# A change to a kernel

A Trainium2 kernel in raw Bass for eight cores. Each change is traced through the code before it is run; then its result is given, and at the end why.

## The inputs

From the reference program:

~~~python
kernel_name = 'mk_seq_postln_d1_jaxref_1024_330853'
def setup_inputs(seed: int = 0):
    np.random.seed(seed)
    _w = jnp.asarray
    def _L0_attn_setup():
        import jax, jax.numpy as jnp
        import numpy as np
        B, N, D_MODEL, H = (4, 2048, 1024, 16)
        key = jax.random.key(seed)
        k1, k2, k3 = jax.random.split(key, 3)
        x = jax.random.normal(k1, (B, N, D_MODEL), dtype=jnp.float32)
        Wqkv = jax.random.normal(k2, (3 * D_MODEL, D_MODEL), dtype=jnp.float32) * 0.02
        bqkv = jnp.zeros((3 * D_MODEL,), dtype=jnp.float32)
        Wo = jax.random.normal(k3, (D_MODEL, D_MODEL), dtype=jnp.float32) * 0.02
        bo = jnp.zeros((D_MODEL,), dtype=jnp.float32)
        return {'x': x, 'Wqkv': Wqkv, 'bqkv': bqkv, 'Wo': Wo, 'bo': bo}
    _L0_attn_in = _L0_attn_setup()
    def _L0_ffn_setup():
        import jax, jax.numpy as jnp
        import numpy as np
        H = 1024
        DFF = 4096
        E_ROUTED = 7
        TOP_K = 2
        def _swiglu(flat, gate_w, up_w, down_w):
            g = flat @ gate_w.T
            up = flat @ up_w.T
            return jax.nn.silu(g) * up @ down_w.T
        key = jax.random.key(seed)
        ks = jax.random.split(key, 8)
        s = 0.02
        return {'x': jax.random.normal(ks[0], (4, 2048, H), jnp.float32), 'shared_up': jax.random.normal(ks[1], (DFF, H), jnp.float32) * s, 'shared_gate': jax.random.normal(ks[2], (DFF, H), jnp.float32) * s, 'shared_down': jax.random.normal(ks[3], (H, DFF), jnp.float32) * s, 'routed_up': jax.random.normal(ks[4], (E_ROUTED, DFF, H), jnp.float32) * s, 'routed_gate': jax.random.normal(ks[5], (E_ROUTED, DFF, H), jnp.float32) * s, 'routed_down': jax.random.normal(ks[6], (E_ROUTED, H, DFF), jnp.float32) * s, 'router_w': jax.random.normal(ks[7], (E_ROUTED, H), jnp.float32) * 0.02}
    _L0_ffn_in = _L0_ffn_setup()
    _d = {
        "L0_attn_x": _L0_attn_in["x"],
        "L0_attn_Wqkv": _L0_attn_in["Wqkv"],
        "L0_attn_bqkv": _L0_attn_in["bqkv"],
        "L0_attn_Wo": _L0_attn_in["Wo"],
        "L0_attn_bo": _L0_attn_in["bo"],
        "L0_ffn_shared_up": _L0_ffn_in["shared_up"],
        "L0_ffn_shared_gate": _L0_ffn_in["shared_gate"],
        "L0_ffn_shared_down": _L0_ffn_in["shared_down"],
        "L0_ffn_routed_up": _L0_ffn_in["routed_up"],
        "L0_ffn_routed_gate": _L0_ffn_in["routed_gate"],
        "L0_ffn_routed_down": _L0_ffn_in["routed_down"],
        "L0_ffn_router_w": _L0_ffn_in["router_w"],
    }
    _x0 = _d["L0_attn_x"]
    _d["L0_attn_x"] = jax.random.normal(jax.random.fold_in(jax.random.key(seed), 1), (4, 4096, 1024), dtype=_x0.dtype)
    del _x0
    return _d
~~~

## The kernel

This version passes the check below. Parts that the changes do not touch are left out, as marked.

~~~python
import numpy as np
import concourse.bass as bass
import concourse.mybir as mybir
from concourse.bass_utils import run_bass_kernel_spmd
F32 = mybir.dt.float32
BF16 = mybir.dt.bfloat16
I32 = mybir.dt.int32
AF = mybir.ActivationFunctionType
ALU = mybir.AluOpType
AX = mybir.AxisListType
B, N, D = 4, 4096, 1024
DFF, NEXP = 4096, 7
TOK = 2048
KC = 8
PAIRS = 8
KT = 32
QCN, QW = 4, 512
NT = 16
FQN = 8
TCN = 4
TILES = (2 * TOK + NEXP * 255) // 256
NCH = 16
CHF = 256
# ... lines 24 to 32 stand in the diff
    bk_c = nc.dram_tensor("bk_c", [128, 8], F32, kind="ExternalInput").ap()
    bo_row = nc.dram_tensor("bo_row", [1, D], F32, kind="ExternalInput").ap()
    bv_row = nc.dram_tensor("bv_row", [1, D], F32, kind="ExternalInput").ap()
    ident32 = nc.dram_tensor("ident32", [128, 128], F32, kind="ExternalInput").ap()
    upper = nc.dram_tensor("upper", [128, 128], F32, kind="ExternalInput").ap()
    grid = nc.dram_tensor("grid", [128, 80], F32, kind="ExternalInput").ap()
    sgt = nc.dram_tensor("sgt", [128, KC, DFF], F32, kind="ExternalInput").ap()
    sut = nc.dram_tensor("sut", [128, KC, DFF], F32, kind="ExternalInput").ap()
    sdt = nc.dram_tensor("sdt", [128, 32, D], F32, kind="ExternalInput").ap()
# ... lines 42 to 66 stand in the diff
    bst = al("bst", [128, 2, 12], F32)
    mv = al("mv", [128, NT, 2], F32)
    lnv = al("lnv", [128, NT], F32)
    rstd = al("rstd", [128, NT], F32)
# ... lines 71 to 76 left out
    adr_i = al("adr_i", [128, 2, NT], I32)
    list_s = al("list_s", [128, BLK], I32)
    widx = al("widx", [128, TILES * NCH], I32)
    esm = al("esm", [128, 4, 8], F32)
# ... lines 81 to 87 stand in the diff
    xgT = al("xgT", [128, 2, KC, 256], BF16)
    s1r = al("s1r", [128, 2, 2, 256], BF16)
    hr = al("hr", [128, 2, 2, 256], BF16)
    y0 = nc.sbuf_base
    ystage = al("ystage", [128, 2, 2, D], F32)
# ... lines 93 to 110 left out
    acc = al("acc", [128, NT, D], F32)
# ... lines 112 to 114 left out
    wo_s = al("wo_s", [128, KC, D], BF16)
    b0 = nc.sbuf_base
    wg, wu, wd = [], [], []
    for i in range(2):
        wg.append(al(f"wg{i}", [128, KC, 512], BF16))
        wu.append(al(f"wu{i}", [128, KC, 512], BF16))
        wd.append(al(f"wd{i}", [128, 4, D], BF16))
    x1T = al("x1T", [128, KC, TOK], BF16)
    a_end = nc.sbuf_base
    assert a_end - a0 == RING * 2 * ROW and a_end <= nc.sbuf_top, (a_end, nc.sbuf_top)
    nc.sbuf_base = a0
    ring = [al(f"ring{i}", [128, ROW], BF16) for i in range(RING)]
    nc.sbuf_base = a0
# ... lines 128 to 169 stand in the diff
    bn_set, ln_set = sem("bn_set"), sem("ln_set")
    x1b_set, xt_done, x1T_set, lg_done = (
        sem("x1b_set"), sem("xt_done"), sem("x1T_set"), sem("lg_done"))
    rt_step, prb_set, rank_done, sort_step = sem("rt_step"), sem("prb_set"), sem("rank_done"), sem("sort_step")
    zero_set, list_out, list_in = sem("zero_set"), sem("list_out"), sem("list_in")
    wg_in, wu_in, wd_in = ([sem(f"{n}{i}") for i in range(2)] for n in ("wg_in", "wu_in", "wd_in"))
    g_done, u_done, silu_set, h_set = sem("g_done"), sem("u_done"), sem("silu_set"), sem("h_set")
    o_done, o_added = sem("o_done"), sem("o_added")
    ring_in = [sem(f"ring_in{i}") for i in range(RING)]
    xg_in, ck_done = sem("xg_in"), sem("ck_done")
    yt_done, yv_set, ya_set = sem("yt_done"), sem("yv_set"), sem("ya_set")
    y_out = [sem("y_out0"), sem("y_out1")]
    yg_in = [sem(f"yg_in{i}") for i in range(3)]
# ... lines 183 to 280 stand in the diff
                    t.wait_ge(z_set, 2 * (i - 1))
                for half in range(2):
                    for kc in range(KC):
                        mm = t.matmul(pb[2 * (i % 2) + half][:], attnT[:, kc, i * 128:(i + 1) * 128],
                                      wo_s[:, kc, half * 512:(half + 1) * 512],
                                      start=(kc == 0), stop=(kc == KC - 1))
                    mm.then_inc(y_done, 1)
            if 2 <= i < NT + 2:
# ... lines 289 to 292 left out
                for kc in range(KC):
                    mm = t.transpose(pbh[4 + j % 2][:, kc * 128:(kc + 1) * 128],
                                     x1b[:, j % 2, kc * 128:(kc + 1) * 128], idbf[:])
                mm.then_inc(xt_done, 1)
            if i >= 3:
                j = i - 3
                t.wait_ge(x1T_set, j + 1)
                for kc in range(KC):
                    mm = t.matmul(pb[6][:, j * 8:j * 8 + 7], x1T[:, kc, j * 128:(j + 1) * 128], rw_s[:, kc, 0:7],
                                  start=(kc == 0), stop=(kc == KC - 1))
                mm.then_inc(lg_done, 1)
        def shared_down(u):
# ... lines 305 to 307 left out
            for o in range(8):
                ts, half = o // 2, o % 2
# ... lines 310 to 313 left out
                for fsub in range(4):
                    mm = t.matmul(pb[4 + o % 4][:], hbuf[:, u % 2, fsub, ts * 128:(ts + 1) * 128],
                                  wd[par][:, fsub, half * 512:(half + 1) * 512],
                                  start=(fsub == 0), stop=(fsub == 3))
                mm.then_inc(o_done, 1)
        for u in range(SH_UNITS):
# ... lines 320 to 325 left out
            for fsub in range(4):
# ... lines 327 to 329 left out
                for kc in range(KC):
                    mm = t.matmul(pb[i % 2][:], wg[par][:, kc, fsub * 128:(fsub + 1) * 128],
                                  x1T[:, kc, tc * 512:(tc + 1) * 512], start=(kc == 0), stop=(kc == KC - 1))
                mm.then_inc(g_done, 1)
                for kc in range(KC):
                    mm = t.matmul(pb[2 + i % 2][:], wu[par][:, kc, fsub * 128:(fsub + 1) * 128],
                                  x1T[:, kc, tc * 512:(tc + 1) * 512], start=(kc == 0), stop=(kc == KC - 1))
                mm.then_inc(u_done, 1)
# ... lines 338 to 345 left out
        def gathered_transpose(tl):
# ... lines 347 to 349 left out
            for sub in range(2):
                for kc in range(KC):
                    mm = t.transpose(pbh[2 * sub + s % 2][:, kc * 128:(kc + 1) * 128],
                                     xg[:, sub, kc * 128:(kc + 1) * 128], idbf[:])
                mm.then_inc(g_done if sub == 0 else u_done, 1)
        def routed_down(k):
# ... lines 356 to 363 left out
            for fb in range(2):
                for sub in range(2):
                    for half in range(2):
                        mm = t.matmul(pb[4 + 2 * sub + half][:], hr[:, k % 2, fb, sub * 128:(sub + 1) * 128],
                                      ring[k % RING][:, 2 * KC * CHF + fb * D + half * 512:2 * KC * CHF + fb * D + half * 512 + 512],
                                      start=(c == 0 and fb == 0), stop=(c == NCH - 1 and fb == 1))
                        if c == NCH - 1 and fb == 1 and half == 1:
                            mm.then_inc(yt_done if sub == 0 else ck_done, 1)
            if c < NCH - 1:
                mm.then_inc(ck_done, 1)
        gathered_transpose(0)
        for k in range(NCK):
# ... lines 376 to 379 left out
            t.wait_ge(ring_in[k % RING], 16 * (k // RING + 1))
# ... lines 381 to 383 left out
            for part in range(2):
                for fb in range(2):
                    for kc in range(KC):
                        w0 = (part * KC + kc) * CHF + fb * 128
                        mm = t.matmul(pb[2 * part + s % 2][:, fb * 256:(fb + 1) * 256],
                                      ring[k % RING][:, w0:w0 + 128], xgT[:, tl % 2, kc, :],
                                      start=(kc == 0), stop=(kc == KC - 1))
                mm.then_inc(g_done if part == 0 else u_done, 1)
            if k > 0:
                routed_down(k - 1)
# ... lines 394 to 454 stand in the diff
                            op0=ALU.subtract, op1=ALU.mult).then_inc(x1_set, 1)
        def evict_x1T(j):
            v.wait_ge(xt_done, j + 1)
            v.tensor_copy(out=x1T[:, :, j * 128:(j + 1) * 128],
                          in_=pbh[4 + j % 2][:].rearrange("p (a b) -> p a b", a=KC)).then_inc(x1T_set, 1)
        for i in range(NT + 3):
            if i < NT:
                v.wait_ge(res_set, i + 1)
                for half in range(2):
                    v.wait_ge(y_done, 2 * i + half + 1)
                    v.tensor_tensor(out=acc[:, i, half * 512:(half + 1) * 512],
                                    in0=acc[:, i, half * 512:(half + 1) * 512],
                                    in1=pb[2 * (i % 2) + half][:], op=ALU.add).then_inc(z_set, 1)
# ... lines 468 to 471 left out
                v.bn_stats(out=bst[:, i % 2, 6:12], in_=acc[:, i, 512:1024]).then_inc(bn_set, 1)
# ... lines 473 to 489 left out
        v.reduce_max(out=vec(0), in_=L, axis=AX.X).then_inc(rt_step, 1)
# ... lines 491 to 493 left out
        v.reduce_sum(out=vec(1), in_=P, axis=AX.X).then_inc(rt_step, 1)
        v.wait_ge(rt_step, 4)
        v.reciprocal(out=vec(2), in_=vec(1)).then_inc(rt_step, 1)
        v.wait_ge(rt_step, 5)
        v.tensor_tensor(out=P, in0=P, in1=vecb(2), op=ALU.mult).then_inc(rt_step, 1)
        v.wait_ge(rt_step, 6)
        v.reduce_max(out=vec(3), in_=P, axis=AX.X).then_inc(rt_step, 1)
# ... lines 501 to 503 left out
        v.scalar_tensor_tensor(out=T1, in0=T1, scalar=-64.0, in1=iota64, op0=ALU.mult, op1=ALU.add).then_inc(sort_step, 1)
        v.wait_ge(sort_step, 2)
        v.tensor_reduce(out=vec(4), in_=T1, axis=AX.X, op=ALU.min).then_inc(sort_step, 1)
# ... lines 507 to 509 left out
        v.scalar_tensor_tensor(out=T2, in0=O1, scalar=-2.0, in1=P, op0=ALU.mult, op1=ALU.add).then_inc(rt_step, 1)
        v.wait_ge(rt_step, 9)
        v.reduce_max(out=vec(5), in_=T2, axis=AX.X).then_inc(rt_step, 1)
# ... lines 513 to 515 left out
        v.scalar_tensor_tensor(out=T1, in0=T1, scalar=-64.0, in1=iota64, op0=ALU.mult, op1=ALU.add).then_inc(sort_step, 1)
        v.wait_ge(sort_step, 5)
        v.tensor_reduce(out=vec(6), in_=T1, axis=AX.X, op=ALU.min).then_inc(sort_step, 1)
# ... lines 519 to 523 left out
        v.tensor_tensor(out=mbf[:].rearrange("p (a b) -> p a b", b=8)[:, :, 0:7], in0=O1, in1=O2,
                        op=ALU.add).then_inc(rt_step, 1)
# ... lines 526 to 528 left out
        v.reciprocal(out=vec(8), in_=vec(7)).then_inc(sort_step, 1)
# ... lines 530 to 589 left out
        def shared_add(u):
            tc = u % TCN
            for o in range(8):
                ts, half = o // 2, o % 2
# ... lines 594 to 598 left out
                dst = acc[:, tc * 4 + ts, half * 512:(half + 1) * 512]
                v.tensor_tensor(out=dst, in0=dst, in1=pb[4 + o % 4][:], op=ALU.add).then_inc(o_added, 1)
        for u in range(SH_UNITS):
            for fsub in range(4):
# ... lines 603 to 607 left out
                v.tensor_tensor(out=hbuf[:, u % 2, fsub, :], in0=s1b[:, fsub, :], in1=pb[2 + i % 2][:],
                                op=ALU.mult).then_inc(h_set, 1)
# ... lines 610 to 614 left out
        def evict_gathered(tl):
            s = gather_step(tl)
            v.wait_ge(g_done, s + 1)
            if tl >= 2:
                v.wait_ge(u_done, chunk_step((tl - 1) * NCH - 1) + 1)
# ... lines 620 to 623 left out
        def evict_tile(tl):
# ... lines 625 to 629 left out
            for half in range(2):
                v.tensor_copy(out=ystage[:, tl % 2, 0, half * 512:(half + 1) * 512],
                              in_=pb[4 + half][:]).then_inc(yv_set, 1)
        evict_gathered(0)
        for k in range(NCK):
# ... lines 635 to 642 left out
            v.tensor_tensor(out=hr[:, k % 2].rearrange("p a b -> p (a b)"),
                            in0=s1r[:, k % 2].rearrange("p a b -> p (a b)"), in1=pb[2 + s % 2][:],
                            op=ALU.mult).then_inc(h_set, 1)
# ... lines 646 to 648 left out
        def finish(i):
# ... lines 650 to 652 left out
            v.tensor_scalar(out=outb[:, i % 3, :], in0=acc[:, i, :], scalar1=mv[:, i, 0:1], scalar2=rstd[:, i:i + 1],
                            op0=ALU.subtract, op1=ALU.mult).then_inc(fo_set, 1)
        for i in range(NT):
            v.wait_ge(yg_in[i % 3], 32 * (i // 3 + 1))
            v.scalar_tensor_tensor(out=acc[:, i, :], in0=yg[:, i % 3, 0, :], scalar=vecs[:, 9, i:i + 1],
                                   in1=acc[:, i, :], op0=ALU.mult, op1=ALU.add).then_inc(f_set, 1)
            v.wait_ge(f_set, 2 * i + 1)
            v.scalar_tensor_tensor(out=acc[:, i, :], in0=yg[:, i % 3, 1, :], scalar=vecs[:, 10, i:i + 1],
                                   in1=acc[:, i, :], op0=ALU.mult, op1=ALU.add).then_inc(f_set, 1)
# ... lines 662 to 664 left out
            v.bn_stats(out=bst[:, i % 2, 0:6], in_=acc[:, i, 0:512])
            v.bn_stats(out=bst[:, i % 2, 6:12], in_=acc[:, i, 512:1024]).then_inc(fbn_set, 1)
            v.wait_ge(fbn_set, i + 1)
            v.bn_aggr(out=mv[:, i, :], in_=bst[:, i % 2, :]).then_inc(fst_set, 1)
            if i >= 1:
# ... lines 670 to 707 stand in the diff
                s.activation(out=lnv[:, i:i + 1], in_=mv[:, i, 1:2], func=AF.Ln, bias=eps_s[:]).then_inc(ln_set, 1)
                s.wait_ge(ln_set, i + 1)
                s.activation(out=rstd[:, i:i + 1], in_=lnv[:, i:i + 1], func=AF.Exp, scale=-0.5).then_inc(rstd_set, 1)
            if i >= 1:
# ... lines 712 to 716 left out
                s.copy(out=x1b[:, j % 2, :], in_=acc[:, j, :]).then_inc(x1b_set, 1)
        s.wait_ge(rt_step, 3)
        s.activation(out=prb[:, :, 0:7], in_=lgt[:, :, 0:7], func=AF.Exp).then_inc(prb_set, 1)
        for i in range(SH_STEPS):
# ... lines 721 to 723 left out
            s.activation(out=s1b[:, i % 4, :], in_=pb[i % 2][:], func=AF.Silu).then_inc(silu_set, 1)
        def evict_tile(tl):
            s.wait_ge(ck_done, (tl + 1) * NCH)
# ... lines 727 to 730 left out
            for half in range(2):
                s.copy(out=ystage[:, tl % 2, 1, half * 512:(half + 1) * 512],
                       in_=pb[6 + half][:]).then_inc(ya_set, 1)
        for k in range(NCK):
            tl, c = k // NCH, k % NCH
# ... lines 736 to 739 left out
            s.activation(out=s1r[:, k % 2].rearrange("p a b -> p (a b)"), in_=pb[st % 2][:],
# ... lines 741 to 744 left out
        for i in range(NT):
            s.wait_ge(fst_set, i + 1)
            s.activation(out=lnv[:, i:i + 1], in_=mv[:, i, 1:2], func=AF.Ln, bias=eps_s[:]).then_inc(fln_set, 1)
# ... lines 748 to 775 stand in the diff
            if fq >= 2:
                g.wait_ge(g_done, (fq - 1) * TCN * 4)
            g.dma_start(out=wg[par][:], in_=sgt[:, :, fs]).then_inc(wg_in[par], 16)
            if fq >= 2:
                g.wait_ge(u_done, (fq - 1) * TCN * 4)
            g.dma_start(out=wu[par][:], in_=sut[:, :, fs]).then_inc(wu_in[par], 16)
# ... lines 782 to 787 stand in the diff
                g.wait_ge(list_out, 16)
                g.wait_ge(rt_step, 25)
                for k in range(2):
                    for i in range(NT):
                        g.indirect_dma_start(out=slot_d, out_offset=bass.IndirectOffsetOnAxis(adr_i[:, k, i:i + 1], 0),
# ... lines 793 to 798 left out
        def gather_tokens(tl):
# ... lines 800 to 802 left out
                g.wait_ge(u_done, gather_step(tl - 1) + 1)
            for sub in range(2):
                g.indirect_dma_start(out=xg[:, sub, :], out_offset=None, in_=x1d,
# ... lines 806 to 811 stand in the diff
                g.wait_ge(o_done, (FQN - 1) * TCN * 8)
            elif k < RING:
# ... lines 814 to 820 stand in the diff
        for i in range(2):
            g.wait_ge(y_out[i], 32 * len(range(i, TILES, 2)))
        for i in range(NT):
            if i >= 3:
                g.wait_ge(f_set, 2 * (i - 2))
            for k in range(2):
# ... lines 827 to 862 stand in the diff
        for tl in range(TILES):
            y.wait_ge(yv_set, 2 * (tl + 1))
            y.dma_start(out=ybuf[tl * 256:tl * 256 + 128, :], in_=ystage[:, tl % 2, 0, :]).then_inc(y_out[tl % 2], 16)
# ... lines 866 to 879 left out
def _pack_inputs(L0_attn_x, L0_attn_Wqkv, L0_attn_bqkv, L0_attn_Wo, L0_attn_bo,
# ... lines 881 to 893 left out
    wqkv_t = np.empty((128, PAIRS, 3, KC, 128), f32)
# ... lines 895 to 898 left out
    bk = bqkv[k_rows]
# ... lines 900 to 902 left out
    bo_row = np.ascontiguousarray(bo.reshape(1, D))
    bv_row = np.ascontiguousarray(bv.reshape(1, D))
# ... lines 905 to 909 left out
    wtab = np.empty((NEXP, NCH, 128, ROW), f32)
    half = KC * CHF
    for part, w in enumerate((L0_ffn_routed_gate, L0_ffn_routed_up)):
# ... lines 913 to 916 left out
    wtab = wtab.reshape(NEXP * NCH * 128, ROW)
# ... lines 918 to 920 left out
    p = np.arange(128)[:, None]
    grid[:, 0:8] = np.arange(8)
    grid[:, 8:16] = np.arange(8) + 64
    grid[:, 16:24] = np.arange(8) * 256
    grid[:, 24:24 + TILES] = np.arange(TILES)
    grid[:, 46:46 + NCH] = np.arange(NCH) * 128 + p
    grid[:, 62:62 + NT] = np.arange(NT) * 128 + p
    shared = dict(wqkv_t=wqkv_t, wo_t=wo_t, bq_c=bq_c, bk_c=bk_c, bo_row=bo_row,
                  bv_row=bv_row, ident32=np.eye(128, dtype=f32),
                  upper=np.triu(np.ones((128, 128), f32), 1), grid=grid,
                  sgt=sgt, sut=sut, sdt=sdt, wtab=wtab, rw_t=rw_t)
    in_maps = []
# ... lines 933 to 943 stand in the diff
    nc = build_nc()
    res = run_bass_kernel_spmd(nc, in_maps, core_ids=list(range(8)))
    full = np.empty((B, N, D), np.float32)
    for c in range(8):
        full[c // 2, (c % 2) * TOK:(c % 2 + 1) * TOK] = res.results[c]["out"]
    return full
~~~

## The check

Each version is built for the chip and then run in the instruction-level simulator with its race detector on. The run must end, and the outputs must be finite and agree with the reference within bounds. A version can fail by a data race, a semaphore race, a deadlock, NaN or inf, wrong values, a read of memory that it has not written, or a refusal by the build. The simulator fills memory that was never written with NaN and refuses most reads of bytes that still belong to an earlier tile.

## Change 1, to the kernel above

~~~diff
--- before.py
+++ after.py
@@ -24,9 +24,28 @@
 ROW = 3 * KC * CHF
 RING = 8
 BLK = 2 * TILES
+ITER = PAIRS * QCN * KT
+ESN = 4
+CONVN = 4
+CONV_A = 14
+MAIN = [(kind, c) for c in range(8) for kind in (("V", "K", "Q") if c < 4 else ("V", "K"))]
+KQ = [m for m in MAIN if m[0] != "V"]
+GROUPS = []
+for m in MAIN:
+    GROUPS.append(m)
+    if m in KQ[2:]:
+        GROUPS.append(("B", KQ.index(m) - 2))
+GROUPS += [("B", 10), ("B", 11)]
+NG = len(GROUPS)
+PARTS = [(j, part) for j in range(NG) for part in range(1 if GROUPS[j][0] == "B" else 4)]
+def parts_before(i):
+    qc, kt = i // KT, i % KT
+    per = len(PARTS) // QCN
+    return per * qc + (min(per, 5 + (kt - 2) * (per - 5) // 22) if kt >= 2 else 0)
 def build_nc():
     nc = bass.Bass("TRN2", target_bir_lowering=False)
-    xkv = nc.dram_tensor("xkv", [N, D], F32, kind="ExternalInput").ap()
+    xt_in = nc.dram_tensor("xt_in", [128, 8, KC, 512], F32, kind="ExternalInput").ap()
+    xq = nc.dram_tensor("xq", [TOK, D], F32, kind="ExternalInput").ap()
     wqkv_t = nc.dram_tensor("wqkv_t", [128, PAIRS, 3, KC, 128], F32, kind="ExternalInput").ap()
     wo_t = nc.dram_tensor("wo_t", [128, KC * D], F32, kind="ExternalInput").ap()
     bq_c = nc.dram_tensor("bq_c", [128, 8], F32, kind="ExternalInput").ap()
@@ -42,25 +61,21 @@
     wtab = nc.dram_tensor("wtab", [NEXP * NCH * 128, ROW], F32, kind="ExternalInput").ap()
     rw_t = nc.dram_tensor("rw_t", [128, KC, 7], F32, kind="ExternalInput").ap()
     out = nc.dram_tensor("out", [TOK, D], F32, kind="ExternalOutput").ap()
-    rscr = nc.dram_tensor("rscr", [8, QW], F32, kind="Internal").ap()
+    wbf = nc.dram_tensor("wbf", [NEXP * NCH * 128, ROW], BF16, kind="Internal").ap()
     x1d = nc.dram_tensor("x1d", [TOK, D], BF16, kind="Internal").ap()
     slot_d = nc.dram_tensor("slot_d", [128 * BLK, 1], I32, kind="Internal").ap()
     ybuf = nc.dram_tensor("ybuf", [TILES * 256, D], F32, kind="Internal").ap()
     al = nc.alloc_sbuf_tensor
-    id32 = al("id32", [128, 128], F32)
     idbf = al("idbf", [128, 128], BF16)
     bq_s = al("bq_s", [128, 8], F32)
     bk_s = al("bk_s", [128, 8], F32)
-    ones_c = al("ones_c", [128, 1], BF16)
-    ones_r = al("ones_r", [1, 128], BF16)
     ones_m = al("ones_m", [128, 128], BF16)
     ones_f = al("ones_f", [128, 16], F32)
     upp_s = al("upp_s", [128, 128], BF16)
     grid_s = al("grid_s", [128, 80], F32)
     rw_s = al("rw_s", [128, KC, 8], BF16)
-    nm_s = al("nm_s", [128, 1], F32)
-    nm_r = al("nm_r", [1, 1], F32)
-    mh_s = al("mh_s", [1, 16], F32)
+    nm_s = al("nm_s", [128, 2], F32)
+    mh_s = al("mh_s", [128, 18], F32)
     eps_s = al("eps_s", [128, 1], F32)
     bob_s = al("bob_s", [128, D], F32)
     x1b = al("x1b", [128, 2, D], BF16)
@@ -81,7 +96,7 @@
     nc.sbuf_base = (nc.sbuf_base + 63) // 64 * 64
     r0 = nc.sbuf_base
     attnT = al("attnT", [128, PAIRS, TOK], BF16)
-    xT = al("xT", [128, 2, KC, TOK], BF16)
+    xT = al("xT", [128, 8, KC, 512], BF16)
     r0_end = nc.sbuf_base
     nc.sbuf_base = r0
     xg = al("xg", [128, 2, D], BF16)
@@ -128,42 +143,36 @@
     yg = al("yg", [128, 3, 2, D], F32)
     outb = al("outb", [128, 3, D], F32)
     nc.sbuf_base = b0
-    K_p = al("K_p", [128, N], BF16)
-    V_p = al("V_p", [128, KT, 130], BF16)
-    q_p = al("q_p", [128, TOK], BF16)
-    sq2 = al("sq2", [128, TOK], BF16)
+    K_p = al("K_p", [128, 2, N], BF16)
+    V_p = al("V_p", [128, 2, KT, 192], BF16)
+    q_p = al("q_p", [128, 2, TOK], BF16)
     wqkv_s = al("wqkv_s", [128, 2, 3, KC, 128], BF16)
-    es = al("es", [128, 2, 3, QW], BF16)
-    den_s = al("den_s", [128, QW], F32)
-    rcpb = al("rcpb", [128, 4, QW], F32)
-    xload = al("xload", [128, 2, D], BF16)
-    stg = al("stg", [128, QW], BF16)
-    bvr_s = al("bvr_s", [1, D], BF16)
+    es = al("es", [128, ESN, 1024], BF16)
+    sq = al("sq", [128, 4, QW], BF16)
+    avs = al("avs", [128, 2, QW], F32)
+    rcp = al("rcp", [128, QW], F32)
+    bvb_s = al("bvb_s", [128, D], BF16)
     assert nc.sbuf_base <= a_end
     pz = nc.psum_base
     pb = [nc.alloc_psum_tensor(f"pb{i}", [128, 512], F32) for i in range(8)]
     nc.psum_base = pz
     pbh = [nc.alloc_psum_tensor(f"pbh{i}", [128, 1024], BF16) for i in range(8)]
     nc.psum_base = pz
-    pTb = nc.alloc_psum_tensor("pTb", [128, 2048], BF16)
+    ps = [nc.alloc_psum_tensor(f"ps{i}", [128, 1024], F32) for i in range(2)]
     nc.psum_base = pz + 8
     g_iota, g_iota64, g_thr = 0, 8, 16
     g_tile, g_row, g_tok = 24, 46, 62
     sem = nc.alloc_semaphore
-    x_in = [sem("x_in0"), sem("x_in1")]
+    x_in = [sem(f"x_in{i}") for i in range(8)]
     const_in, constb_in, const_set = sem("const_in"), sem("constb_in"), sem("const_set")
-    tr_done, tr_copied = sem("tr_done"), sem("tr_copied")
+    bvb_in, bob_in = sem("bvb_in"), sem("bob_in")
     wqkv_in = [sem("wqkv_in0"), sem("wqkv_in1")]
-    k_done, k_copied = sem("k_done"), sem("k_copied")
-    v_done, v_copied = sem("v_done"), sem("v_copied")
-    q_done, q_copied = sem("q_done"), sem("q_copied")
-    sq_set, sqsum_done, mx_set = sem("sq_set"), sem("sqsum_done"), sem("mx_set")
+    proj_done, proj_copied, sq_set, mx_set = sem("proj_done"), sem("proj_copied"), sem("sq_set"), sem("mx_set")
     mx_step, ln_step, nm_set = sem("mx_step"), sem("ln_step"), sem("nm_set")
-    nm_out, nm_in = sem("nm_out"), sem("nm_in")
     s_done, exp_done, av_done = sem("s_done"), sem("exp_done"), sem("av_done")
-    rcp_set, rcp_out, rcp_in = sem("rcp_set"), sem("rcp_out"), sem("rcp_in")
-    attn_set, stg_out = sem("attn_set"), sem("stg_out")
+    avs_set, rcp_set, attn_set = sem("avs_set"), sem("rcp_set"), sem("attn_set")
     x1d_out = [sem("x1d_out0"), sem("x1d_out1")]
+    conv_out = [sem(f"conv_out{i}") for i in range(CONVN)]
     res_in, res_set = sem("res_in"), sem("res_set")
     y_done, z_set, st_set, rstd_set, x1_set = (
         sem("y_done"), sem("z_set"), sem("st_set"), sem("rstd_set"), sem("x1_set"))
@@ -183,98 +192,72 @@
     f_set, fst_set, fbn_set, fln_set, frs_set, fo_set = (
         sem("f_set"), sem("fst_set"), sem("fbn_set"), sem("fln_set"), sem("frs_set"), sem("fo_set"))
     store_out = [sem(f"store_out{i}") for i in range(3)]
-    NQK = QCN * KT * 2
     SH_UNITS = FQN * TCN
     SH_STEPS = SH_UNITS * 4
     NCK = TILES * NCH
-    def s_index(hp, qc, kc, h2):
-        return ((hp * QCN + qc) * KT + kc) * 2 + h2 + 1
     def chunk_step(k):
         t, c = k // NCH, k % NCH
         return SH_STEPS + 1 + 17 * t + c + (1 if c == NCH - 1 and t < TILES - 1 else 0)
     def gather_step(t):
         return SH_STEPS if t == 0 else SH_STEPS + 17 * t - 1
     def tensor_program(t):
-        t.wait_ge(const_in, 16 * 5)
-        t.wait_ge(constb_in, 16 * 5)
-        for n in range(256):
-            tt, kc = n // KC, n % KC
-            if kc == 0:
-                t.wait_ge(x_in[tt % 2], 16 * (tt // 2 + 1))
-            if n >= 2:
-                t.wait_ge(tr_copied, n - 1)
-            po = (n % 2) * 1024
-            t.transpose(pTb[:, po:po + 128], xload[:, tt % 2, kc * 128:(kc + 1) * 128],
-                        idbf[:]).then_inc(tr_done, 1)
+        def project(hp, j, part):
+            kind, c = GROUPS[j]
+            n = hp * NG + j
+            bank = pb[6 + n % 2]
+            if part == 0:
+                if n >= 2:
+                    t.wait_ge(proj_copied, n - 1)
+                if kind == "B":
+                    t.wait_ge(sq_set, hp * 12 + c + 1)
+                else:
+                    t.wait_ge(x_in[c], 16)
+            if kind == "B":
+                mm = t.matmul(bank[:], ones_m[:], sq[:, c % 4, :], start=True, stop=True)
+            elif kind == "V":
+                for kc in range(KC):
+                    mm = t.matmul(bank[:, part * 128:(part + 1) * 128], xT[:, c, kc, part * 128:(part + 1) * 128],
+                                  wqkv_s[:, hp % 2, 2, kc, :], start=(kc == 0), stop=(kc == KC - 1))
+            else:
+                for kc in (2 * part, 2 * part + 1):
+                    mm = t.matmul(bank[:], wqkv_s[:, hp % 2, 1 if kind == "K" else 0, kc, :], xT[:, c, kc, :],
+                                  start=(kc == 0), stop=(kc == KC - 1))
+            if kind == "B" or part == 3:
+                mm.then_inc(proj_done, 1)
         t.wait_ge(const_set, 1)
-        t.wait_ge(tr_copied, 256)
-        for hp in range(PAIRS):
-            wpar = hp % 2
-            t.wait_ge(wqkv_in[wpar], 16 * (hp // 2 + 1))
-            if hp > 0:
-                t.wait_ge(exp_done, hp * NQK)
-            for ncn in range(8):
-                bank = ncn % 2
-                if ncn >= 2:
-                    t.wait_ge(k_copied, hp * 8 + ncn - 1)
-                for kc in range(KC):
-                    mm = t.matmul(pb[bank][:], wqkv_s[:, wpar, 1, kc, :],
-                                  xT[:, ncn // 4, kc, (ncn % 4) * 512:(ncn % 4 + 1) * 512],
-                                  start=(kc == 0), stop=(kc == KC - 1))
-                mm.then_inc(k_done, 1)
-            for kt in range(KT):
-                bank = 2 + kt % 2
-                if kt >= 2:
-                    t.wait_ge(v_copied, hp * KT + kt - 1)
-                for kc in range(KC):
-                    t.matmul(pb[bank][:, 0:128], xT[:, kt // 16, kc, (kt % 16) * 128:(kt % 16 + 1) * 128],
-                             wqkv_s[:, wpar, 2, kc, :], start=(kc == 0), stop=False)
-                t.matmul(pb[bank][:, 0:128], ones_r[:], bvr_s[0:1, hp * 128:(hp + 1) * 128],
-                         start=False, stop=True).then_inc(v_done, 1)
-            if hp > 0:
-                t.wait_ge(attn_set, hp * 8)
-            for qc in range(QCN):
-                bank = 4 + qc % 2
-                if qc >= 2:
-                    t.wait_ge(q_copied, hp * 4 + qc - 1)
-                for kc in range(KC):
-                    mm = t.matmul(pb[bank][:], wqkv_s[:, wpar, 0, kc, :],
-                                  xT[:, 0, kc, qc * 512:(qc + 1) * 512],
-                                  start=(kc == 0), stop=(kc == KC - 1))
-                mm.then_inc(q_done, 1)
-            for ch in range(12):
-                mb = 6 + ch % 2
-                if ch % 4 == 0:
-                    t.wait_ge(sq_set, hp * 3 + ch // 4 + 1)
-                if ch >= 2:
-                    t.wait_ge(mx_set, hp * 12 + ch - 1)
-                t.matmul(pb[mb][0:1, :], ones_c[:], sq2[:, (ch % 4) * 512:(ch % 4 + 1) * 512],
-                         start=True, stop=True).then_inc(sqsum_done, 1)
-            t.wait_ge(k_copied, hp * 8 + 8)
-            t.wait_ge(v_copied, (hp + 1) * KT)
-            t.wait_ge(q_copied, hp * 4 + 4)
-            t.wait_ge(mx_set, hp * 12 + 12)
-            for qc in range(QCN):
-                if qc >= 2:
-                    t.wait_ge(attn_set, hp * 8 + 2 * (qc - 1))
-                for kc in range(KT + 2):
-                    for h2 in range(2):
-                        if kc < KT:
-                            hs = slice(h2 * 64, h2 * 64 + 64)
-                            if s_index(0, qc, kc, h2) > 4:
-                                t.wait_ge(exp_done, s_index(hp, qc, kc, h2) - 4)
-                            t.matmul(pb[2 * h2 + kc % 2][:], K_p[hs, kc * 128:(kc + 1) * 128],
-                                     q_p[hs, qc * 512:(qc + 1) * 512],
-                                     start=True, stop=True).then_inc(s_done, 1)
-                    if kc >= 2:
-                        ka = kc - 2
-                        for h2 in range(2):
-                            t.wait_ge(exp_done, s_index(hp, qc, ka, h2))
-                            t.matmul(pb[4 + (2 * qc + h2) % 4][0:65, :], V_p[:, ka, h2 * 65:h2 * 65 + 65],
-                                     es[:, h2, ka % 3, :], start=(ka == 0),
-                                     stop=(ka == KT - 1)).then_inc(av_done, 1)
+        t.wait_ge(wqkv_in[0], 16)
+        for j, part in PARTS:
+            project(0, j, part)
+        for it in range(ITER + 2):
+            hp, qc, kt = it // (QCN * KT), it // KT % QCN, it % KT
+            if it < ITER:
+                if qc == 0 and kt == 0:
+                    t.wait_ge(proj_copied, NG * (hp + 1))
+                if it >= 2:
+                    t.wait_ge(exp_done, it - 1)
+                for h2 in range(2):
+                    hs = slice(h2 * 64, h2 * 64 + 64)
+                    t.matmul(ps[it % 2][:, h2 * 512:(h2 + 1) * 512], K_p[hs, hp % 2, kt * 128:(kt + 1) * 128],
+                             q_p[hs, hp % 2, qc * 512:(qc + 1) * 512],
+                             start=True, stop=True).then_inc(s_done, 1)
+            if it >= 2:
+                ia = it - 2
+                ka, pa = ia % KT, ia // (QCN * KT) % 2
+                t.wait_ge(exp_done, ia + 1)
+                if ka == 0 and ia > 0:
+                    t.wait_ge(avs_set, 2 * (ia // KT))
+                t.matmul(pb[4][:], V_p[:, pa, ka, 0:128], es[:, ia % ESN, 0:512],
+                         start=(ka == 0), stop=(ka == KT - 1))
+                t.matmul(pb[5][:], V_p[:, pa, ka, 64:192], es[:, ia % ESN, 512:1024],
+                         start=(ka == 0), stop=(ka == KT - 1)).then_inc(av_done, 1)
+            if it < ITER and hp + 1 < PAIRS:
+                i = it % (QCN * KT)
+                if i == 0:
+                    t.wait_ge(wqkv_in[(hp + 1) % 2], 16 * ((hp + 1) // 2 + 1))
+                for j, part in PARTS[parts_before(i):parts_before(i + 1)]:
+                    project(hp + 1, j, part)
         t.wait_ge(attn_set, PAIRS * 8)
-        t.wait_ge(stg_out, 16 * PAIRS * QCN)
+        t.wait_ge(constb_in, 16 * 4)
         for i in range(NT + 3):
             if i < NT:
                 if i >= 2:
@@ -394,61 +377,84 @@
         routed_down(NCK - 1)
     def vector_program(v):
         v.memset(eps_s[:], 1e-5)
-        v.memset(ones_c[:], 1.0)
-        v.memset(ones_r[:], 1.0)
         v.memset(ones_m[:], 1.0)
         v.memset(ones_f[:], 1.0)
         v.memset(zero_i[:], 0).then_inc(zero_set, 1)
-        v.memset(V_p[:, :, 64:65], 1.0)
-        v.memset(V_p[:, :, 129:130], 1.0).then_inc(const_set, 1)
+        v.memset(V_p[:, :, :, 64:128], 1.0).then_inc(const_set, 1)
         v.wait_ge(const_set, 1)
-        v.wait_ge(const_in, 16 * 5)
+        v.wait_ge(const_in, 16 * 3)
+        v.wait_ge(bvb_in, 16)
         v.tensor_copy(out=tok_i[:], in_=grid_s[:, g_tok:g_tok + NT]).then_inc(zero_set, 1)
-        for hp in range(PAIRS):
-            for ncn in range(8):
-                v.wait_ge(k_done, hp * 8 + ncn + 1)
-                v.tensor_scalar(out=K_p[:, ncn * 512:(ncn + 1) * 512], in0=pb[ncn % 2][:],
-                                scalar1=bk_s[:, hp:hp + 1], scalar2=None, op0=ALU.add).then_inc(k_copied, 1)
-            if hp > 0:
-                v.wait_ge(av_done, hp * NQK)
-            for kt in range(KT):
-                v.wait_ge(v_done, hp * KT + kt + 1)
-                v.tensor_copy(out=bass.AP(V_p, kt * 130, [[KT * 130, 128], [65, 2], [1, 64]]),
-                              in_=pb[2 + kt % 2][:, 0:128]).then_inc(v_copied, 1)
-            for qc in range(QCN):
-                v.wait_ge(q_done, hp * 4 + qc + 1)
-                v.tensor_scalar(out=q_p[:, qc * 512:(qc + 1) * 512], in0=pb[4 + qc % 2][:],
-                                scalar1=bq_s[:, hp:hp + 1], scalar2=None, op0=ALU.add).then_inc(q_copied, 1)
-            for ch in range(12):
-                v.wait_ge(sqsum_done, hp * 12 + ch + 1)
-                v.reduce_max(out=mh_s[0:1, ch:ch + 1], in_=pb[6 + ch % 2][0:1, :], axis=AX.X).then_inc(mx_set, 1)
-            v.wait_ge(mx_set, hp * 12 + 12)
-            v.reduce_max(out=mh_s[0:1, 12:13], in_=mh_s[0:1, 0:4], axis=AX.X)
-            v.reduce_max(out=mh_s[0:1, 13:14], in_=mh_s[0:1, 4:12], axis=AX.X).then_inc(mx_step, 1)
-            v.wait_ge(mx_step, hp * 2 + 1)
-            v.tensor_tensor(out=mh_s[0:1, 14:15], in0=mh_s[0:1, 12:13], in1=mh_s[0:1, 13:14],
+        def evict_projection(hp, j):
+            kind, c = GROUPS[j]
+            n = hp * NG + j
+            bank = pb[6 + n % 2]
+            v.wait_ge(proj_done, n + 1)
+            if j == 0 and hp >= 2:
+                v.wait_ge(s_done, 2 * QCN * KT * (hp - 1))
+                v.wait_ge(av_done, QCN * KT * (hp - 1))
+            if kind == "V":
+                v.tensor_tensor(out=V_p[:, hp % 2, 4 * c:4 * c + 4, :].rearrange("p a (b d) -> p a b d", b=3)[:, :, 0:3:2, :],
+                                in0=bank[:].rearrange("p (a b d) -> p a b d", a=4, b=2),
+                                in1=bvb_s[:, hp * 128:(hp + 1) * 128].rearrange("p (b d) -> p b d", b=2)
+                                .unsqueeze(1).broadcast_to([128, 4, 2, 64]),
+                                op=ALU.add).then_inc(proj_copied, 1)
+            elif kind == "B":
+                if hp > 0:
+                    v.wait_ge(mx_step, 2 * hp)
+                bk, bc = KQ[c]
+                col = bc if bk == "Q" else 4 + bc
+                v.reduce_max(out=mh_s[:, col:col + 1], in_=bank[:], axis=AX.X).then_inc(proj_copied, 1)
+            else:
+                b = KQ.index((kind, c))
+                dst = (K_p if kind == "K" else q_p)[:, hp % 2, c * 512:(c + 1) * 512]
+                bias = (bk_s if kind == "K" else bq_s)[:, hp:hp + 1]
+                v.tensor_scalar(out=dst, in0=bank[:], scalar1=bias, scalar2=None, op0=ALU.add).then_inc(proj_copied, 1)
+                v.wait_ge(proj_copied, n + 1)
+                if hp * 12 + b >= 4:
+                    m = hp * 12 + b - 4
+                    v.wait_ge(proj_done, m // 12 * NG + GROUPS.index(("B", m % 12)) + 1)
+                v.tensor_tensor(out=sq[:, b % 4, :], in0=dst, in1=dst, op=ALU.mult).then_inc(sq_set, 1)
+        def bound(hp):
+            v.wait_ge(proj_copied, NG * (hp + 1))
+            v.reduce_max(out=mh_s[:, 12:13], in_=mh_s[:, 0:4], axis=AX.X)
+            v.reduce_max(out=mh_s[:, 13:14], in_=mh_s[:, 4:12], axis=AX.X).then_inc(mx_step, 1)
+            v.wait_ge(mx_step, 2 * hp + 1)
+            v.tensor_tensor(out=mh_s[:, 14:15], in0=mh_s[:, 12:13], in1=mh_s[:, 13:14],
                             op=ALU.mult).then_inc(mx_step, 1)
-            v.wait_ge(ln_step, hp * 2 + 2)
-            v.tensor_scalar(out=nm_r[:], in0=nm_r[:], scalar1=-0.125, scalar2=None,
+            v.wait_ge(ln_step, 2 * hp + 2)
+            if hp >= 2:
+                v.wait_ge(exp_done, QCN * KT * (hp - 1))
+            v.tensor_scalar(out=nm_s[:, hp % 2:hp % 2 + 1], in0=mh_s[:, 15:16], scalar1=-0.125, scalar2=None,
                             op0=ALU.mult).then_inc(nm_set, 1)
-            for qc in range(QCN):
-                for h2 in range(2):
-                    j = (hp * QCN + qc) * 2 + h2
-                    bank = pb[4 + (2 * qc + h2) % 4]
-                    rs = (2 * qc + h2) % 4
-                    v.wait_ge(av_done, s_index(hp, qc, KT - 1, h2))
-                    if j > 0:
-                        v.wait_ge(rcp_out, 16 * j)
-                    v.reciprocal(out=den_s[64:65, :], in_=bank[64:65, :]).then_inc(rcp_set, 1)
-                    v.wait_ge(rcp_in, 16 * (j + 1))
-                    if h2 == 0:
-                        v.tensor_tensor(out=attnT[0:64, hp, qc * 512:(qc + 1) * 512], in0=bank[0:64, :],
-                                        in1=rcpb[0:64, rs, :], op=ALU.mult).then_inc(attn_set, 1)
-                    else:
-                        if j > 1:
-                            v.wait_ge(stg_out, 16 * (hp * QCN + qc))
-                        v.tensor_tensor(out=stg[0:64, :], in0=bank[0:64, :], in1=rcpb[0:64, rs, :],
-                                        op=ALU.mult).then_inc(attn_set, 1)
+        def evict_attention(n):
+            hp, qs = n // QCN, slice(n % QCN * 512, n % QCN * 512 + 512)
+            v.wait_ge(av_done, KT * (n + 1))
+            if n > 0:
+                v.wait_ge(attn_set, 2 * n)
+            v.tensor_copy(out=avs[:, 0, :], in_=pb[4][:]).then_inc(avs_set, 1)
+            v.tensor_copy(out=avs[:, 1, :], in_=pb[5][:]).then_inc(avs_set, 1)
+            v.wait_ge(avs_set, 2 * n + 2)
+            v.reciprocal(out=rcp[0:64, :], in_=avs[64:128, 0, :])
+            v.reciprocal(out=rcp[64:128, :], in_=avs[0:64, 1, :]).then_inc(rcp_set, 1)
+            v.wait_ge(rcp_set, n + 1)
+            v.tensor_tensor(out=attnT[0:64, hp, qs], in0=avs[0:64, 0, :], in1=rcp[0:64, :],
+                            op=ALU.mult).then_inc(attn_set, 1)
+            v.tensor_tensor(out=attnT[64:128, hp, qs], in0=avs[64:128, 1, :], in1=rcp[64:128, :],
+                            op=ALU.mult).then_inc(attn_set, 1)
+        for j in range(NG):
+            evict_projection(0, j)
+        bound(0)
+        for it in range(ITER + 2):
+            hp, i = it // (QCN * KT), it % (QCN * KT)
+            if it >= 2 and (it - 1) % KT == 0:
+                evict_attention((it - 2) // KT)
+            if it < ITER and hp + 1 < PAIRS:
+                for j, part in PARTS[parts_before(i):parts_before(i + 1)]:
+                    if part == 3 or GROUPS[j][0] == "B":
+                        evict_projection(hp + 1, j)
+                if i == 122:
+                    bound(hp + 1)
         def normalise(i):
             v.wait_ge(rstd_set, i + 1)
             v.tensor_scalar(out=acc[:, i, :], in0=acc[:, i, :], scalar1=mv[:, i, 0:1], scalar2=rstd[:, i:i + 1],
@@ -670,38 +676,23 @@
                 finish(i - 1)
         finish(NT - 1)
     def scalar_program(s):
-        for n in range(256):
-            tt, kc = n // KC, n % KC
-            s.wait_ge(tr_done, n + 1)
-            s.copy(out=xT[:, tt // 16, kc, (tt % 16) * 128:(tt % 16 + 1) * 128],
-                   in_=pTb[:, (n % 2) * 1024:(n % 2) * 1024 + 128]).then_inc(tr_copied, 1)
-        for hp in range(PAIRS):
-            s.wait_ge(q_copied, hp * 4 + 4)
-            if hp > 0:
-                s.wait_ge(sqsum_done, hp * 12)
-            s.activation(out=sq2[:], in_=q_p[:], func=AF.Square).then_inc(sq_set, 1)
-            for half in range(2):
-                s.wait_ge(sqsum_done, hp * 12 + half * 4 + 4)
-                s.wait_ge(k_copied, hp * 8 + 8)
-                s.activation(out=sq2[:], in_=K_p[:, half * 2048:(half + 1) * 2048],
-                             func=AF.Square).then_inc(sq_set, 1)
-            s.wait_ge(mx_step, hp * 2 + 2)
-            s.activation(out=mh_s[0:1, 15:16], in_=mh_s[0:1, 14:15], func=AF.Ln).then_inc(ln_step, 1)
-            s.wait_ge(ln_step, hp * 2 + 1)
-            if hp > 0:
-                s.wait_ge(nm_out, 16 * hp)
-            s.activation(out=nm_r[:], in_=mh_s[0:1, 15:16], func=AF.Exp, scale=0.5).then_inc(ln_step, 1)
-            s.wait_ge(nm_in, 16 * (hp + 1))
-            for qc in range(QCN):
-                for kc in range(KT):
-                    for h2 in range(2):
-                        s.wait_ge(s_done, s_index(hp, qc, kc, h2))
-                        if kc >= 3:
-                            s.wait_ge(av_done, s_index(hp, qc, kc - 3, h2))
-                        elif hp * QCN + qc > 0:
-                            s.wait_ge(av_done, s_index(hp, qc - 1, (30, 31, 29)[kc], h2))
-                        s.activation(out=es[:, h2, kc % 3, :], in_=pb[2 * h2 + kc % 2][:], func=AF.Exp,
-                                     scale=0.125, bias=nm_s[:]).then_inc(exp_done, 1)
+        def bound_root(hp):
+            s.wait_ge(mx_step, 2 * hp + 2)
+            s.activation(out=mh_s[:, 15:16], in_=mh_s[:, 14:15], func=AF.Ln).then_inc(ln_step, 1)
+            s.wait_ge(ln_step, 2 * hp + 1)
+            s.activation(out=mh_s[:, 15:16], in_=mh_s[:, 15:16], func=AF.Exp, scale=0.5).then_inc(ln_step, 1)
+        bound_root(0)
+        for it in range(ITER):
+            hp, i = it // (QCN * KT), it % (QCN * KT)
+            if i == 0:
+                s.wait_ge(nm_set, hp + 1)
+            s.wait_ge(s_done, 2 * (it + 1))
+            if it >= ESN:
+                s.wait_ge(av_done, it - ESN + 1)
+            s.activation(out=es[:, it % ESN, :], in_=ps[it % 2][:], func=AF.Exp, scale=0.125,
+                         bias=nm_s[:, hp % 2:hp % 2 + 1]).then_inc(exp_done, 1)
+            if i == 124 and hp + 1 < PAIRS:
+                bound_root(hp + 1)
         for i in range(NT + 1):
             if i < NT:
                 s.wait_ge(st_set, i + 1)
@@ -748,28 +739,36 @@
             s.wait_ge(fln_set, i + 1)
             s.activation(out=rstd[:, i:i + 1], in_=lnv[:, i:i + 1], func=AF.Exp, scale=-0.5).then_inc(frs_set, 1)
     def gpsimd_program(g):
+        n_conv = NEXP * NCH
+        def convert(b0, b1):
+            for b in range(b0, b1):
+                if b >= CONVN:
+                    g.wait_ge(conv_out[b % CONVN], 16 * (b // CONVN))
+                g.dma_start(out=wbf[b * 128:(b + 1) * 128, :].rearrange("p (a b) -> p a b", b=2048),
+                            in_=wtab[b * 128:(b + 1) * 128, :].rearrange("p (a b) -> p a b", b=2048)
+                            ).then_inc(conv_out[b % CONVN], 16)
+        g.dma_start(out=wqkv_s[:, 0], in_=wqkv_t[:, 0, :, :, :]).then_inc(wqkv_in[0], 16)
+        for c in range(8):
+            g.dma_start(out=xT[:, c], in_=xt_in[:, c]).then_inc(x_in[c], 16)
+            if c == 0:
+                g.dma_start(out=bvb_s[:], in_=bass.AP(bv_row.tensor, 0, [[0, 128], [1, D]])).then_inc(bvb_in, 16)
+        g.dma_start(out=wqkv_s[:, 1], in_=wqkv_t[:, 1, :, :, :]).then_inc(wqkv_in[1], 16)
         g.dma_start(out=idbf[:], in_=ident32).then_inc(constb_in, 16)
         g.dma_start(out=upp_s[:], in_=upper).then_inc(constb_in, 16)
-        g.dma_start(out=bvr_s[:], in_=bv_row).then_inc(constb_in, 16)
         g.dma_start(out=rw_s[:, :, 0:7], in_=rw_t).then_inc(constb_in, 16)
         g.dma_start(out=wo_s[:].rearrange("p a b -> p (a b)"), in_=wo_t).then_inc(constb_in, 16)
-        for tt in range(32):
-            if tt >= 2:
-                g.wait_ge(tr_copied, 8 * (tt - 1))
-            g.dma_start(out=xload[:, tt % 2, :],
-                        in_=xkv[tt * 128:(tt + 1) * 128, :]).then_inc(x_in[tt % 2], 16)
-        for hp in range(PAIRS):
-            if hp >= 2:
-                g.wait_ge(q_done, 4 * (hp - 1))
+        for hp in range(2, PAIRS):
+            g.wait_ge(proj_done, NG * (hp - 1))
             g.dma_start(out=wqkv_s[:, hp % 2], in_=wqkv_t[:, hp, :, :, :]).then_inc(wqkv_in[hp % 2], 16)
-        g.wait_ge(q_done, 4 * PAIRS)
+            convert((hp - 2) * CONV_A, (hp - 1) * CONV_A)
+        g.wait_ge(proj_done, NG * PAIRS)
         for i in range(NT):
-            g.dma_start(out=acc[:, i, :], in_=xkv[i * 128:(i + 1) * 128, :]).then_inc(res_in, 16)
+            g.dma_start(out=acc[:, i, :], in_=xq[i * 128:(i + 1) * 128, :]).then_inc(res_in, 16)
+        g.wait_ge(bob_in, 16)
         for i in range(NT):
             g.wait_ge(res_in, 16 * NT)
             g.tensor_tensor(out=acc[:, i, :], in0=acc[:, i, :], in1=bob_s[:], op=ALU.add).then_inc(res_set, 1)
         g.wait_ge(attn_set, PAIRS * 8)
-        g.wait_ge(stg_out, 16 * PAIRS * QCN)
         for fq in range(FQN):
             par = fq % 2
             fs = slice(fq * 512, (fq + 1) * 512)
@@ -782,6 +781,7 @@
             if fq >= 2:
                 g.wait_ge(o_done, (fq - 1) * TCN * 8)
             g.dma_start(out=wd[par][:], in_=sdt[:, 4 * fq:4 * fq + 4, :]).then_inc(wd_in[par], 16)
+            convert(6 * CONV_A + fq * (n_conv - 6 * CONV_A) // FQN, 6 * CONV_A + (fq + 1) * (n_conv - 6 * CONV_A) // FQN)
             if fq == 1:
                 g.wait_ge(zero_set, 2)
                 g.dma_start(out=slot_d.rearrange("(p b) o -> p (b o)", p=128), in_=zero_i[:]).then_inc(list_out, 16)
@@ -806,6 +806,8 @@
                                      in_offset=bass.IndirectOffsetOnAxis(list_s[:, 2 * tl + sub:2 * tl + sub + 1], 0),
                                      ).then_inc(xg_in, 16)
         gather_tokens(0)
+        for i in range(CONVN):
+            g.wait_ge(conv_out[i], 16 * len(range(i, n_conv, CONVN)))
         for k in range(NCK):
             tl, c = k // NCH, k % NCH
             if k < 3:
@@ -814,7 +816,7 @@
                 g.wait_ge(o_done, SH_UNITS * 8)
             else:
                 g.wait_ge(ck_done, k - RING + 1)
-            g.indirect_dma_start(out=ring[k % RING][:], out_offset=None, in_=wtab,
+            g.indirect_dma_start(out=ring[k % RING][:], out_offset=None, in_=wbf,
                                  in_offset=bass.IndirectOffsetOnAxis(widx[:, k:k + 1], 0)).then_inc(ring_in[k % RING], 16)
             if c == 9 and tl < TILES - 1:
                 gather_tokens(tl + 1)
@@ -827,36 +829,10 @@
                 g.indirect_dma_start(out=yg[:, i % 3, k, :], out_offset=None, in_=ybuf,
                                      in_offset=bass.IndirectOffsetOnAxis(slot_i[:, k, i:i + 1], 0)).then_inc(yg_in[i % 3], 16)
     def sync_program(y):
-        y.dma_start(out=id32[:], in_=ident32).then_inc(const_in, 16)
         y.dma_start(out=bq_s[:], in_=bq_c).then_inc(const_in, 16)
         y.dma_start(out=bk_s[:], in_=bk_c).then_inc(const_in, 16)
         y.dma_start(out=grid_s[:], in_=grid).then_inc(const_in, 16)
-        y.dma_start(out=bob_s[:], in_=bass.AP(bo_row.tensor, 0, [[0, 128], [1, D]])).then_inc(const_in, 16)
-        for hp in range(PAIRS):
-            y.wait_ge(nm_set, hp + 1)
-            y.dma_start(out=bass.AP(rscr.tensor, 7 * QW, [[QW, 1], [1, 1]]), in_=nm_r[:]).then_inc(nm_out, 16)
-            y.wait_ge(nm_out, 16 * (hp + 1))
-            if hp > 0:
-                y.wait_ge(exp_done, hp * NQK)
-            y.dma_start(out=nm_s[:], in_=bass.AP(rscr.tensor, 7 * QW, [[0, 128], [1, 1]])).then_inc(nm_in, 16)
-            y.wait_ge(nm_in, 16 * (hp + 1))
-            for qc in range(QCN):
-                for h2 in range(2):
-                    j = (hp * QCN + qc) * 2 + h2
-                    rs = j % 4
-                    y.wait_ge(rcp_set, j + 1)
-                    y.dma_start(out=bass.AP(rscr.tensor, rs * QW, [[QW, 1], [1, QW]]),
-                                in_=den_s[64:65, :]).then_inc(rcp_out, 16)
-                    y.wait_ge(rcp_out, 16 * (j + 1))
-                    if j >= 4:
-                        y.wait_ge(attn_set, j - 3)
-                    y.dma_start(out=rcpb[:, rs, :],
-                                in_=bass.AP(rscr.tensor, rs * QW, [[0, 128], [1, QW]])).then_inc(rcp_in, 16)
-                    y.wait_ge(rcp_in, 16 * (j + 1))
-                y.wait_ge(attn_set, j + 1)
-                y.dma_start(out=attnT[64:128, hp, qc * 512:(qc + 1) * 512],
-                            in_=stg[0:64, :]).then_inc(stg_out, 16)
-                y.wait_ge(stg_out, 16 * (hp * QCN + qc + 1))
+        y.dma_start(out=bob_s[:], in_=bass.AP(bo_row.tensor, 0, [[0, 128], [1, D]])).then_inc(bob_in, 16)
         for i in range(NT):
             y.wait_ge(x1b_set, i + 1)
             y.dma_start(out=x1d[i * 128:(i + 1) * 128, :], in_=x1b[:, i % 2, :]).then_inc(x1d_out[i % 2], 16)
@@ -933,11 +909,9 @@
     for c in range(8):
         b, h = c // 2, c % 2
         xb = x[b]
-        if h == 0:
-            xr = np.ascontiguousarray(xb)
-        else:
-            xr = np.ascontiguousarray(np.concatenate([xb[TOK:], xb[:TOK]], 0))
-        in_maps.append(dict(shared, xkv=xr))
+        own, other = xb[h * TOK:(h + 1) * TOK], xb[(1 - h) * TOK:(2 - h) * TOK]
+        xt = np.concatenate([own, other], 0).T.reshape(KC, 128, 8, 512).transpose(1, 2, 0, 3)
+        in_maps.append(dict(shared, xt_in=np.ascontiguousarray(xt), xq=np.ascontiguousarray(own)))
     return in_maps
 def kernel(**inputs):
     in_maps = _pack_inputs(**inputs)
~~~

### Trace

**Step 1. Hunks in order.**
- Module lines: adds ITER, ESN, CONVN, CONV_A, MAIN, KQ, GROUPS, PARTS, `parts_before`; `xkv` becomes `xt_in` and `xq`.
- DRAM and small tiles: adds `wbf`; drops `rscr`, `id32`, `ones_c`, `ones_r`, `nm_r`; reshapes `nm_s`, `mh_s`.
- `xT` becomes [128, 8, KC, 512].
- Attention tiles at `b0`: K_p, V_p, q_p doubled; `es` four slots of 1024; adds `sq`, `avs`, `rcp`, `bvb_s`; `ps` covers banks 0-3.
- Semaphores: adds `proj_*`, `avs_set`, `conv_out`, `bvb_in`, `bob_in`, eight `x_in`.
- Tensor, vector, scalar programs: the next pair's projections interleave with attention.
- GpSimd: transposed loads, `convert` from `wtab` to `wbf`, ring gather from `wbf`.
- Sync: bounce DMAs removed.
- Host: packs `xt_in`, `xq`.

**Step 2. Schedule tables.** MAIN has 4·3 + 4·2 = 20 entries and KQ 12. GROUPS gains ten B entries for `KQ[2:]`, then B10 and B11: NG = 32. PARTS = 80 + 12 = 92, per = 23. `parts_before(0)` = 0, at 1: 0, at 2: 5, at 24: 5 + 22·18//22 = 23, at 32: 23, at 128: 92. No part is lost or repeated, and the last one is issued at i = 119, before `if i == 122`.

**Step 3. SBUF, near the limit.** From b0 the later tiles take 6·8192 + 32768 = 81920 bytes. The new ones: K_p 16384, V_p 24576, q_p 8192, wqkv_s 12288, es 8192, sq 4096, avs 4096, rcp 2048, bvb_s 2048. The running sum is 40960, 49152, 61440, 69632, 73728, 77824, 79872, 81920. It equals `a_end`, so `assert nc.sbuf_base <= a_end` holds. xT keeps 65536 bytes; the small tiles shrink by `id32`'s 512 against growth of a few bytes. ROW·2·RING = 98304 = wo_s 16384 + 81920 is unaltered.

**Step 4. Layout of inputs.** `.T.reshape(KC, 128, 8, 512).transpose(1, 2, 0, 3)` gives [p, c, kc, token], with d = kc·128 + p, own tokens in c = 0..3. Q uses only c < 4. V part a of chunk c lands in bank columns a·128 and goes to key tile 4c + a. Key order is the same for K and V. Values agree.

**Step 5. Projection banks.** Could group n overwrite a bank still being read? `t.wait_ge(proj_copied, n - 1)` requires groups 0..n-2 evicted, and every kind increments `proj_copied` once. V has four `start` groups in one bank. The Trainium skill says a first matmul clears bits of the whole bank, not data; each part finishes before the next starts, so nothing accumulates onto cleared bits. K and Q split their chain over four parts with other matmuls between, all in other banks; its bits survive.

**Step 6. Square sums and `sq`.** B c follows KQ c+2 and waits `sq_set, hp * 12 + c + 1`. KQ b reuses slot b % 4 after B(b-4); for b = 11 that is B7, issued before K7. For hp = 1, b = 0 it is B8 of pair 0, value 0·32 + index + 1. No cycle: that B is always earlier on the tensor queue. Columns 0-3 take Q, 4-11 K, matching the two reduces. `v.wait_ge(mx_step, 2 * hp)` protects the previous pair's columns.

**Step 7. Does `bound` deadlock?** Vector stops at i = 122 for `ln_step`, which scalar raises after the exp of i = 124. Meanwhile tensor needs vector only for projections (finished by 119) and for `avs_set` at the next ka = 0, which is i = 2 of the next pair; the prior one was served at i = 97. Tensor and scalar therefore reach 124 and vector is released. `mh_s[:, 15:16]` is overwritten only after scalar passed `nm_set, hp + 1`; `nm_s` slot reuse waits `exp_done, QCN * KT * (hp - 1)`.

**Step 8. Attention loop.** Trip it = 0 writes banks 0 and 1; it = 2 rewrites them after `exp_done` ≥ 1. Scalar waits `s_done` ≥ 2(it+1), both heads. es slot at it = 4 waits `av_done` ≥ 1, so AV 0 has read it. AV ia waits `exp_done, ia + 1`. A 1024-wide read crosses two banks; the Trainium skill allows reading several PSUM banks with one instruction. The two row tiles of S go to different banks, so its row-tile collision rule is kept.

**Step 9. Evicting.** n = 0 is done at it = 33, after AV 31 makes `av_done` 32; tensor's ia = 32 at it = 34 waits `avs_set` ≥ 2. The last, n = 31, is at it = 1025 inside `range(ITER + 2)`. V_p columns are V0, ones, V1: slice 0:128 puts sums in partitions 64-127, slice 64:192 puts them in 0-63. The reciprocals cross partitions 64 to 0 and back with one input; the multiplies take inputs that start in the same quadrant. The Trainium skill's quadrant hazard concerns two SBUF inputs in different quadrants, which is absent here. The next `avs` write waits `attn_set, 2 * n`.

**Step 10. Double buffers.** Pair 2's first eviction waits `s_done` 256 and `av_done` 128. AV 127 is issued at it = 129, before that iteration's projections, so the wait is met. Ones in V_p's middle columns come from the memset of both halves; evictions write `0:3:2` only.

**Step 11. V eviction operands.** in0 is PSUM with dims 4, 2, 64; in1 is SBUF with a stride-0 dim; the output steps 192, 128, 1. One PSUM input, all dims after the partition are free steps: legal. `bvb_in` is waited before.

**Step 12. GpSimd.** `wqkv_s` of hp = 2 waits `proj_done` 32, all pair-0 projections. Each `conv_out` has one DMA in flight: b = 4 waits 16. Convert covers 6·14 = 84, then fq·28//8 up to 112; the final waits are 16·28 each, before any ring gather. Casting DRAM to DRAM on this queue is what the Trainium skill prescribes. `acc` loads wait `proj_done` 256, after the last xT read, and `bob_in` precedes the adds.

**Step 13. Removed waits and aliases.** `stg_out` vanishes with the DMA that wrote attnT; vector now writes it directly, covered by `attn_set` 64. wg, wu, wd overwrite K_p, V_p, q_p after that count, which implies all S and AV are done; x1T lies over es, avs and the rest, also dead. `idbf`, `upp_s`, `rw_s`, `wo_s` are covered by `constb_in` 64. Whether unprinted lines still use `id32` or `ones_r` cannot be seen.

**Step 14. Weighing.** No fault was found. The riskiest new access is the interleaved rewriting of K_p/V_p halves, closed by `v.wait_ge(av_done, QCN * KT * (hp - 1))` with its `s_done` companion. Remaining doubt is the exact space fit and the partition-shifted reciprocals. The forecast is a pass.

Verdict before the run: it passes the check (chance of passing: 88 in 100).

### Result

The version passed the check. It also gave the right result on a Trainium2 chip.

## Why change 1 passed

A near version read memory that it had not written, or went out of bounds:

~~~text
RuntimeError: Attempt to read data for psum tensor ps0 (id: 17) accessed memory that's potentially conflicting with
  - pb0 (line 157, 
~~~

From that version to this one:

~~~diff
--- before.py
+++ after.py
@@ -238,5 +238,5 @@
                 for h2 in range(2):
                     hs = slice(h2 * 64, h2 * 64 + 64)
-                    t.matmul(pb[2 * (it % 2) + h2][:], K_p[hs, hp % 2, kt * 128:(kt + 1) * 128],
+                    t.matmul(ps[it % 2][:, h2 * 512:(h2 + 1) * 512], K_p[hs, hp % 2, kt * 128:(kt + 1) * 128],
                              q_p[hs, hp % 2, qc * 512:(qc + 1) * 512],
                              start=True, stop=True).then_inc(s_done, 1)
~~~

Banks 0 to 3 carry three names. `pb` is allocated first, then `nc.psum_base = pz` rewinds for `pbh`, and again for `ps`, which lays two 1024-wide tensors over the same four banks. Scalar now evicts both heads with one read, `in_=ps[it % 2][:]`. The scores are safe because the matmul writes under that name too: `ps[it % 2][:, h2 * 512:(h2 + 1) * 512]`, each half exactly one bank.

The near version wrote `pb[2 * (it % 2) + h2][:]`: the same banks, since `ps0` spans `pb0` and `pb1`. Its message says a read of `ps0` is "potentially conflicting with" `pb0`. The message, cut off, does not print the reader; it is the Exp, the only instruction that reads `ps`, a name that is new in this change. The deciding rule, from the message and the check's statement, is that most reads, the Exp's among them, are refused where the bytes still belong to another tensor. Neither the semaphores nor the addresses differ. The Trainium skill describes banks, so harm on a chip looks unlikely for the near version (not run).

Order is closed separately: scalar waits `s_done, 2 * (it + 1)`, so both heads have landed, and tensor waits `exp_done, it - 1` before it rewrites a pair of banks.

The trace in hindsight. The forecast was right. Step 8 decided the attention loop: it = 2 needs `exp_done` 1, it = 4 needs `av_done` 1, and the Exp waits for both heads. The tables (32 groups, 92 parts), the 81920 bytes and the waits were recounted. Step 8 has a gap: it says "Trip it = 0 writes banks 0 and 1" and never checks that the writer uses the name `ps` that the Exp reads, which is the near version's fault. Step 13 left `id32` and `ones_r` in unprinted lines open; the build and run settle that. They also settle step 14's "exact space fit" and "partition-shifted reciprocals".

To carry over. When a change lays a wider PSUM tensor over existing banks to merge reads, check that whatever last wrote the bytes before each such read used the reader's tensor name, as well as the right banks and semaphore counts.
